# A change to a kernel

A Trainium2 kernel in raw Bass. Each change is traced through the code before it is run; then its result is given, and at the end why.

## The inputs

The reference program's inputs, by name, type and shape:

~~~text
x: float32 [6250, 128]
src: int32 [200000]
dst: int32 [200000]
edge_attr_64: float32 [200000, 64]
L0_gnn_W_e: float32 [64, 128]
L0_gnn_b_e: float32 [128]
L0_gnn_eps: float32 [1]
L0_gnn_W1: float32 [128, 256]
L0_gnn_b1: float32 [256]
L0_gnn_gamma: float32 [256]
L0_gnn_beta: float32 [256]
L0_gnn_W2: float32 [256, 128]
L0_gnn_b2: float32 [128]
L1_gnn_W0: float32 [128, 128]
L1_gnn_b0: float32 [128]
L1_gnn_W1: float32 [128, 128]
L1_gnn_b1: float32 [128]
L1_gnn_W2: float32 [128, 128]
L1_gnn_b2: float32 [128]
~~~

## The kernel

This version passes the check below. Parts that the changes do not touch are left out, as marked.

~~~python
from contextlib import ExitStack
import concourse.bass as bass
from concourse import mybir
F32 = mybir.dt.float32
F32R = mybir.dt.float32r
BF16 = mybir.dt.bfloat16
F16 = mybir.dt.float16
U8 = mybir.dt.uint8
I32 = mybir.dt.int32
ALU = mybir.AluOpType
ACT = mybir.ActivationFunctionType
AX_X = mybir.AxisListType.X
P = 128
J = 8
GE = P * J
W = 72
R = 4
D = 10
XB = 5
RB = 16
RE = 3
RING = 5
SLOTS = 4
TC = J + 2
FLAG_STEP = 20
PC = 7
CB = 50
BY_DVE = 4
WIDE = 2
TOP12 = -4096
MAGIC = 12582912.0
FREE_COL = 500
IN_TABLE = "the tables hold offsets of these banks and blocks, made from node numbers below N"
def cdiv(a, b):
    return -(-a // b)
def build(nc, E, x_flat, x_rows, x_cols, src_slots, src_chunks, dst_rows, dst_slots, dst_chunks, edge_cols, we_rows, par_cols,
          w1_rows, w2_rows, wg_rows, b2_row, out):
    N, F = out.shape
    FE = edge_cols.shape[1]
    H = w1_rows.shape[1]
    NT = cdiv(N, P)
    NP = NT * P
    NL = N - (NT - 1) * P
    KW = cdiv(N, W)
    NA = max(NP, KW * W) + W
    G = cdiv(E, GE)
    GF = E // GE
    REST = E - GF * GE
    TP = REST // J
    G1 = G - P
    CH = G * J
    NCHK = cdiv(E, P)
    HC = NT * D
    NBLK = N // D
    PIECES = NT // PC
    NCB = cdiv(NBLK, CB)
    LASTC = (NBLK - CB * (NCB - 1)) * D
    NB = cdiv(N, 512)
# ... lines 59 to 62 left out
    hws = nc.dram_tensor("hws_scratch", (NP, F), F32)
    x1s = nc.dram_tensor("x1_spill", (NP, F), F32)
    tscr = nc.dram_tensor("table_scratch", (2 * P, 5 * J), I32)
    adj = nc.dram_tensor("adjacency", (P, NBLK + 8, HC), U8)
    with ExitStack() as ctx:
        def sb(name, shape, dt=F32):
            return ctx.enter_context(nc.sbuf_tensor(name, shape, dt))
        def sem(name):
            return ctx.enter_context(nc.semaphore(name))
        def here():
            return cdiv(nc.sbuf_base, 32) * 32
# ... lines 74 to 90 left out
        flag_i = sb("flag_i", [1, 2], I32)
        csum = sb("csum", [P, 2, NCB * PIECES])
        dinv_c = sb("dinv_c", [P, NT])
        stats = sb("stats", [P, NT, 6])
        stat2 = sb("stat2", [P, 2, NB, 6])
        mv = sb("mv", [P, NT, 2])
        rstd = sb("rstd", [P, NT])
        shift = sb("shift", [P, NT])
        bn = sb("bn", [P, 2, 4])
        gmm = sb("gmm", [P, 2, 3])
        blocks = sb("blocks", [P, 2, TC + J])
        cid = sb("cid", [P, 2, TC])
        over = sb("over", [P, 2, TC])
        small = sb("small", [P, 3, 2, J])
        fin = sb("fin", [P, 2, J])
        back = sb("back", [P, 2, J])
        tenth = sb("tenth", [P, 2, 2, J])
        fifth = sb("fifth", [P, 2, J])
        odd = sb("odd", [P, 2, J])
        bank = sb("bank", [P, 4, 2, J])
        wrap = sb("wrap", [P, 4, 2, J])
        basei = sb("basei", [1, G], I32)
        dead_at = here()
        iota_c = sb("iota_c", [P, 2 * HC], F16)
        idx = sb("idx", [P, G, J], I32)
        rel = sb("rel", [P, G, J])
        key = sb("key", [P, CH])
        low2 = sb("low2", [P, CH], F16)
        tab = sb("tab", [3, G * 2 * J], I32)
        work = sb("work", [P, 8160])
        xn_at = here()
        xn = sb("xn", [P, NT, F])
        dead_end = nc.sbuf_base
        acc_at = here()
        acc = sb("acc", [P, 2, NA])
        z_at = here()
        z = sb("z", [P, 2, NP])
        hT = z[:, 0, :]
        dinv_r = acc[:, 1, 0:NP]
        zf = z[:, :, :].rearrange("p a n -> p (a n)")
        gath = work[:, 0:R * J * F].rearrange("p (r j f) -> p r j f", r=R, j=J)
        eaT = work[:, 4096:4096 + RE * J * P].rearrange("p (r j e) -> p r j e", r=RE, j=J)
        onehot = sb("onehot", [P, 2, J, W])
        dst_r = zf[:, 0:2 * TC * P].rearrange("p (t c e) -> p t c e", t=2, c=TC).bitcast(I32)
        dst_c = zf[:, 2560:2560 + CH].bitcast(I32)
        src_c = zf[:, 4128:4128 + CH].bitcast(I32)
        dst_s = zf[:, 5696:5696 + CH].rearrange("p (g j) -> p g j", j=J).bitcast(I32)
        raw_q = zf[:, 7264:7264 + CH]
        raw_hi = zf[:, 8832:8832 + CH].bitcast(I32)
        diag = zf[:, 10400:10400 + 2 * P].rearrange("p (t e) -> p t e", t=2)
        tabi = zf[:, 10656:10656 + 10 * J].rearrange("p (t k) -> p t k", t=2).bitcast(I32)
        hot = zf[:, 0:RB * HC].bitcast(BF16).rearrange("p (r n) -> p r n", r=RB)
        lows = zf[:, RB * HC:RB * HC + 2 * J * P // 2].bitcast(BF16).rearrange("p (s q n) -> p s q n", s=2, q=J)
        full_at = 4096 + RE * J * P
        full = work[:, full_at:full_at + SLOTS * HC // 2].bitcast(U8).rearrange("p (s n) -> p s n", s=SLOTS)
        wide_at = dead_at
        rowt_at = cdiv(wide_at + WIDE * PC * CB * D * 4, 32) * 32
        halves_at = rowt_at + 2 * 2 * 2048
        halves = nc.alloc_sbuf_tensor_at("halves", [P, 2, NT, F], F32R, offset=halves_at)
        rowt = nc.alloc_sbuf_tensor_at("rowt", [P, 2, 512], F32, offset=rowt_at)
        cut = nc.alloc_sbuf_tensor_at("cut", [P, 2, 512], F32, offset=rowt_at + 4096)
        wide = nc.alloc_sbuf_tensor_at("wide", [P, WIDE, PC, CB * D], F32R, offset=wide_at)
        counts = [nc.alloc_sbuf_tensor_at(f"counts{i}", [P, CB, HC], U8, offset=at)
                  for i, at in enumerate((acc_at, z_at + NP * 4))]
        x1b = z[:, 1, :].rearrange("p (t f) -> p t f", t=NT)
        assert halves_at + 2 * NT * F * 4 <= dead_end and CB * HC <= NP * 4
        psE0 = ctx.enter_context(nc.psum_tensor("psE0", [P, J, P], F32))
        psA = ctx.enter_context(nc.psum_tensor("psA", [P, 5, 512], F32))
        psS = ctx.enter_context(nc.psum_tensor("psS", [P, 512], F32))
        psT0 = psA[:, 4, :]
        psE = [psE0, psA[:, 0:2, :].rearrange("p b (a e) -> p (b a) e", e=P)]
        psT = [psT0, psA[:, 2, :]]
        ring = psA[:, :, :].rearrange("p b n -> p (b n)")
        win = psS[:, 0:2 * W].rearrange("p (a w) -> p a w", a=2)
        x_in = sem("x_in")
        idx_in = sem("idx_in")
        cols_in = sem("cols_in")
        dst_in = sem("dst_in")
        slots_in = sem("slots_in")
        chunks_in = sem("chunks_in")
        we_in = sem("we_in")
        cols_par_in = sem("cols_par_in")
        base_ok = sem("base_ok")
        base_mm = sem("base_mm")
        par_in = sem("par_in")
        const_ok = sem("const_ok")
        passed = sem("passed")
        step = sem("step")
        ident_ok = sem("ident_ok")
        eps_ok = sem("eps_ok")
        bad_ok = sem("bad_ok")
        low_ok = sem("low_ok")
        rel_ok = sem("rel_ok")
        col_mm = sem("col_mm")
        agg0_ok = sem("agg0_ok")
        deg0_ok = sem("deg0_ok")
        tab_ok = sem("tab_ok")
        tab_out = sem("tab_out")
        tab_in = sem("tab_in")
        ea_in = [sem(f"ea_in{i}") for i in range(RE)]
        rows_in = [sem(f"rows_in{i}") for i in range(R)]
        edge_mm = sem("edge_mm")
        sum_ok = sem("sum_ok")
        msg_ok = sem("msg_ok")
        hot_ok = sem("hot_ok")
        win_mm = sem("win_mm")
        win_added = sem("win_added")
        chunk_ok = sem("chunk_ok")
        chunk_mm = sem("chunk_mm")
        evac_ok = sem("evac_ok")
        stored = [sem(f"stored{i}") for i in range(SLOTS)]
        mlp_mm = sem("mlp_mm")
        z_ok = sem("z_ok")
        bn_ok = sem("bn_ok")
        y_ok = sem("y_ok")
        o_mm = sem("o_mm")
        o_ok = sem("o_ok")
        x1_ok = sem("x1_ok")
        x1_out = sem("x1_out")
        x1_back = sem("x1_back")
        ln_stat = sem("ln_stat")
        ln_var = sem("ln_var")
        ln_dev = sem("ln_dev")
        ln_inv = sem("ln_inv")
        ln_ok = sem("ln_ok")
        bias_ok = sem("bias_ok")
        dev_c = sem("dev_c")
        dev_r = sem("dev_r")
        inv_r = sem("inv_r")
        var_ok = sem("var_ok")
        dev_ok = sem("dev_ok")
        col_ok = sem("col_ok")
        root_ok = sem("root_ok")
        t_mm = sem("t_mm")
        t_ok = sem("t_ok")
        over_ok = sem("over_ok")
        over_mm = sem("over_mm")
        flag_ok = sem("flag_ok")
        a_in = [sem(f"a_in{k}") for k in range(2)]
        wide_ve = sem("wide_ve")
        wide_act = sem("wide_act")
        wide_used = sem("wide_used")
        wide_used2 = sem("wide_used2")
        d_cut = sem("d_cut")
        d_high = sem("d_high")
        d_hw = sem("d_hw")
        d_taken = sem("d_taken")
        d_split = sem("d_split")
        d_mm = sem("d_mm")
        d_out = sem("d_out")
        d_h = sem("d_h")
        f_mm = sem("f_mm")
        f_ok = sem("f_ok")
        out_in = sem("out_in")
        N_CONST = 8
        N_PAR = 4
        POOLE = [mybir.EngineType.Pool]
        SPE = [mybir.EngineType.SP]
        ACTE = [mybir.EngineType.Activation]
        PEE = [mybir.EngineType.PE]
        DVEE = [mybir.EngineType.DVE]
        STEP_E, STEP_O, STEP_C, STEP_V, STEP_S = range(5)
        def number(engines, ap, low, high):
            return nc.values_load(ap, engines=engines, min_val=low, max_val=high,
                                  skip_runtime_bounds_check_because=IN_TABLE)
        def numbers(engines, ap, low, high):
            return nc.values_load_multi_w_load_instructions(ap, engines=engines, min_val=low, max_val=high,
                                                            skip_runtime_bounds_check_because=IN_TABLE)[1]
        def apart(eng):
            eng.sem_inc(passed, 1)
        def either(eng, engines, k, general_path):
            eng.wait_ge(flag_ok, k + 1)
            general = number(engines, flag_i[0:1, k:k + 1], 0, 1)
            with eng.If(general):
                general_path(eng)
            with eng.Else():
                apart(eng)
        def size(g):
            return P if g < GF else TP
        def unit(lay, b, c):
            return (lay * NCB + b) * PIECES + c
        def alone(q):
            return WIDE <= q % (NCB * PIECES) < PIECES
        def shares_ve(q):
            return sum(not alone(k) for k in range(q + 1))
        def ready_after(c):
            return min((PC * c + PC - 1) // 4 + 1, NB4 - 1)
        def blocks_in(b):
            return min(CB, NBLK - CB * b)
        def widen(q, b, t0, t1):
            nb = blocks_in(b)
            to = wide[:, q % WIDE, t0:t1, 0:nb * D].rearrange("p a (k d) -> p a k d", d=D)
            c = q % PIECES
            fro = counts[b_slot(q)][:, 0:nb, D * (PC * c + t0):D * (PC * c + t1)].rearrange("p k (a d) -> p a k d", d=D)
            return to, fro
        def b_slot(q):
            return (q // PIECES) % 2
        def load_ea(sp, g):
            if g >= RE:
                sp.wait_ge(edge_mm, g - RE + 1)
            sp.dma_start(eaT[0:FE, g % RE, :, :], edge_cols[g, :, :, :]).then_inc(ea_in[g % RE], 16)
# ... lines 292 to 299 left out
        def general_index_loads(sp, sems, with_src):
            sp.dma_start(g_dst, dst_slots[:, :, :]).then_inc(sems["dst"], 16)
            if with_src:
                sp.dma_start(idx[:, :, :], src_slots[:, :, :]).then_inc(sems["idx"], 16)
        def general_groups(eng, body):
            with eng.Fori(0, GF) as g:
                body(g, P)
            body(GF, TP)
        def general_stage(act, sems, at, g, n):
            act.wait_ge(sems["done"], at * KW + g * KW + 1)
            act.activation(g_stage[0:n, :], idx[0:n, bass.ds(g, 1), :].rearrange("p a j -> p (a j)"), ACT.Copy
                           ).then_inc(sems["stage"], 1)
        def general_gather(gp, sems, table, at, g, n):
            gp.wait_ge(sems["stage"], at + g + 1)
            apart(gp)
            for j in range(J):
                gp.indirect_dma_start(g_rows[0:n, j, :], None, table, bass.IndirectOffsetOnAxis(ap=g_stage[0:n, j:j + 1], axis=0)
                                      ).then_inc(sems["rows"], 16)
        def general_window_mm(pe, sems, at, g, n, degrees):
            with pe.Fori(0, KW) as k:
                pe.wait_ge(sems["hot"], at * KW + g * KW + k + 1)
                pe.wait_ge(sems["done"], at * KW + g * KW + k + 1)
                for j in range(J):
                    mm = pe.matmul(psS[:, 0:W], g_rows[0:n, j, :], onehot[0:n, 0, j, :], start=(j == 0), stop=(j == J - 1))
                if degrees:
                    high = onehot[0:n, 0, :, :].bitcast(BF16).rearrange("p j (w h) -> p j w h", h=2)
                    for j in range(J):
                        mm = pe.matmul(psS[:, W:2 * W], ones_b[0:n, :], high[:, j, :, 1], start=(j == 0), stop=(j == J - 1))
                mm.then_inc(sems["mm"], 1)
# ... lines 329 to 343 left out
        def general_sum_sp(sp):
            general_index_loads(sp, sem_s, False)
            sp.wait_ge(win_added, G)
            sp.dma_start(acc[:, 0, 0:NP], x_cols[:, :]).then_inc(sem_s["cols"], 16)
            def body(g, n):
                sp.wait_ge(sem_s["done"], g * KW + 1)
                part = edge_cols[bass.ds(g, 1), :, :, :].rearrange("a k j p -> k (a j p)")
                sp.dma_start(eaT[0:FE, 0, :, :].rearrange("k j p -> k (j p)"), part).then_inc(sem_s["ea"], 16)
            general_groups(sp, body)
        def general_sum_pool(gp):
            general_groups(gp, lambda g, n: general_gather(gp, sem_s, x_flat[:, :], 0, g, n))
        def general_sum_act(act):
            def body(g, n):
                general_stage(act, sem_s, 0, g, n)
                act.wait_ge(sem_s["sum"], g + 1)
                act.activation(g_rows[0:n, :, :], g_rows[0:n, :, :], ACT.Relu).then_inc(sem_s["msg"], 1)
            general_groups(act, body)
        def general_sum_pe(pe):
            def body(g, n):
                pe.wait_ge(sem_s["ea"], 16 * g + 16)
                for j in range(J):
                    mm = pe.matmul(psE0[0:n, j, :], eaT[0:FE + 1, 0, j, 0:n], we[:, :], start=True, stop=True)
                mm.then_inc(sem_s["prod"], 1)
                pe.wait_ge(sem_s["msg"], g + 1)
                apart(pe)
                general_window_mm(pe, sem_s, 0, g, n, True)
            general_groups(pe, body)
            pe.wait_ge(sem_s["done"], G * KW + 1)
# ... lines 372 to 383 left out
            def body(g, n):
                ve.wait_ge(sem_s["rows"], 16 * J * g + 16 * J)
                ve.wait_ge(sem_s["prod"], g + 1)
                ve.tensor_tensor(g_rows[0:n, :, :], psE0[0:n, :, :], g_rows[0:n, :, :], ALU.add).then_inc(sem_s["sum"], 1)
                ve.wait_ge(sem_s["done"], g * KW + 1)
                general_window_add(ve, sem_s, 0, g, n, True)
            general_groups(ve, body)
            ve.wait_ge(sem_s["done"], G * KW + 1)
        def general_layers_sp(sp):
            general_index_loads(sp, sem_g, True)
            for lay in range(3):
                for b in range(NB4):
                    n = min(4, NT - 4 * b)
                    sp.wait_ge(sem_g["row"], lay * NB4 + (b + 1))
                    sp.dma_start(hws[4 * b * P:(4 * b + n) * P, :].rearrange("(t p) f -> p t f", p=P),
                                 xn[:, 4 * b:4 * b + n, :]).then_inc(sem_g["table"], 16)
            sp.wait_ge(sem_g["table"], 48 * NB4)
        def general_layers_pool(gp):
            for lay in range(3):
                gp.wait_ge(sem_g["table"], (lay + 1) * (16 * NB4))
                general_groups(gp, lambda g, n: general_gather(gp, sem_g, hws[:, :], lay * G, g, n))
        def general_layers_act(act):
            act.wait_ge(sem_g["idx"], 16)
            for lay in range(3):
                act.wait_ge(sem_g["acc0"], lay * NB + NB)
                general_groups(act, lambda g, n: general_stage(act, sem_g, lay * G, g, n))
                for b in range(NB):
                    n = min(512, NP - 512 * b)
                    act.wait_ge(sem_g["scaled"], lay * NB + (b + 1))
                    act.activation(hT[:, 512 * b:512 * b + n], acc[:, 0, 512 * b:512 * b + n], ACT.Relu,
                                   bias=bg[:, lay:lay + 1]).then_inc(sem_g["h"], 1)
                act.wait_ge(sem_g["h"], lay * NB + NB)
# ... lines 416 to 443 left out
                def body(g, n):
                    pe.wait_ge(sem_g["rows"], 16 * J * (lay * G) + 16 * J * g + 16 * J)
                    apart(pe)
                    general_window_mm(pe, sem_g, lay * G, g, n, False)
# ... lines 448 to 465 left out
                    if lay > 0 and b == 0:
                        ve.wait_ge(sem_g["table"], lay * 16 * NB4)
                    ve.tensor_tensor(xn[:, 4 * b:4 * b + n, :], psT[b % 2][:, 0:P * n].rearrange("p (a e) -> p a e", a=n),
                                     dinv_c[:, 4 * b:4 * b + n].unsqueeze(2).to_broadcast([P, n, F]), ALU.mult
                                     ).then_inc(sem_g["row"], 1)
                for b in range(NB):
                    n = min(512, NP - 512 * b)
                    ve.wait_ge(sem_g["self"], lay * NB + (b + 1))
                    ve.tensor_tensor(acc[:, 0, 512 * b:512 * b + n], psE[b % 2][:, 0:4, :].rearrange("p a e -> p (a e)")[:, 0:n],
                                     dinv_r[:, 512 * b:512 * b + n], ALU.mult).then_inc(sem_g["acc0"], 1)
                ve.wait_ge(sem_g["acc0"], lay * NB + NB)
                apart(ve)
                general_groups(ve, lambda g, n: general_window_add(ve, sem_g, lay * G, g, n, False))
                ve.wait_ge(sem_g["done"], (lay + 1) * G * KW + 1)
                for b in range(NB):
                    n = min(512, NP - 512 * b)
                    ve.tensor_tensor(acc[:, 0, 512 * b:512 * b + n], acc[:, 0, 512 * b:512 * b + n],
                                     dinv_r[:, 512 * b:512 * b + n], ALU.mult).then_inc(sem_g["scaled"], 1)
                ve.wait_ge(sem_g["h"], lay * NB + NB)
        block = ctx.enter_context(nc.Block())
        @block.sync
        def _(sp):
            sp.dma_start(idx[:, :, :], src_slots[:, :, :]).then_inc(idx_in, 16)
            for g in range(RE):
                load_ea(sp, g)
            sp.wait_ge(tab_ok, 1)
            sp.dma_start(tscr[:, :].rearrange("(t p) k -> p t k", p=P), tabi[:, :, :]).then_inc(tab_out, 16)
            sp.wait_ge(tab_out, 16)
            sp.dma_start(tab[0:2, :].rearrange("r (g i) -> r g i", i=2 * J),
                         tscr[0:G, 0:4 * J].rearrange("g (r i) -> r g i", i=2 * J)).then_inc(tab_in, 16)
            sp.dma_start(tab[2:3, 0:G * J].rearrange("r (g i) -> r g i", i=J),
                         tscr[0:G, 4 * J:5 * J].rearrange("g (r i) -> r g i", r=1)).then_inc(tab_in, 16)
            sp.wait_ge(tab_in, 32)
            def store(p, at):
                sp.wait_ge(evac_ok, 2 * p + 2)
                if p >= 1:
                    sp.wait_ge(stored[(p - 1) % SLOTS], 16 * ((p - 1) // SLOTS + 1))
                sp.dma_start(adj[:, bass.ds(at, 2), :].rearrange("p a n -> p (a n)"), full[:, p % SLOTS, :]
                             ).then_inc(stored[p % SLOTS], 16)
            for s in range(G):
                if s + RE < G:
                    load_ea(sp, s + RE)
                at = numbers(SPE, tab[2:3, J * s:J * s + J], 0, NBLK + 6)
                for i in range(J // 2):
                    store(J // 2 * s + i, at[2 * i])
            either(sp, SPE, 0, general_sum_sp)
            for i in range(SLOTS):
                sp.wait_ge(stored[i], 16 * ((J // 2 * G + SLOTS - 1 - i) // SLOTS))
            for lay in range(3):
                for b in range(NCB):
                    q = unit(lay, b, 0)
                    if lay == 0 and b == 0:
                        sp.wait_ge(mlp_mm, NB)
                    elif lay == 0 and b == 1:
                        for r in range(NB4):
                            n = min(4, NT - 4 * r)
                            sp.wait_ge(x1_ok, r + 1)
                            sp.dma_start(x1s[4 * r * P:(4 * r + n) * P, :].rearrange("(t p) f -> p t f", p=P),
                                         xn[:, 4 * r:4 * r + n, :]).then_inc(x1_out, 16)
                        sp.wait_ge(o_mm, NB4)
                    if q >= 2 * PIECES:
                        sp.wait_ge(wide_ve, shares_ve(q - PIECES - 1))
                        sp.wait_ge(wide_act, q - PIECES)
                    nb = blocks_in(b)
                    sp.dma_start(counts[b_slot(q)][:, 0:nb, :], adj[:, CB * b + 1:CB * b + 1 + nb, :]).then_inc(a_in[b_slot(q)], 16)
            sp.wait_ge(wide_ve, shares_ve(unit(2, NCB - 2, PIECES - 1)))
            sp.wait_ge(wide_act, unit(2, NCB - 1, 0))
            sp.dma_start(x1b[:, :, :], x1s[:, :].rearrange("(t p) f -> p t f", p=P)).then_inc(x1_back, 16)
            either(sp, SPE, 1, general_layers_sp)
            for b in range(NB4):
                n = min(4, NT - 4 * b)
                sp.wait_ge(f_ok, min(4 * (b + 1), NT))
                if b < NB4 - 1:
                    sp.dma_start(out[4 * b * P:4 * (b + 1) * P, :].rearrange("(t p) f -> p t f", p=P),
                                 x1b[:, 4 * b:4 * b + n, :]).then_inc(out_in, 16)
                else:
                    sp.dma_start(out[(NT - 1) * P:N, :], x1b[0:NL, NT - 1, :]).then_inc(out_in, 16)
            sp.wait_ge(out_in, 16 * NB4)
        @block.gpsimd
        def _(gp):
            gp.iota(iota_c[:, :], [[1, 2 * HC]], base=0, channel_multiplier=0,
                    allow_small_or_imprecise_dtypes=True).then_inc(const_ok, 1)
            gp.iota(pid[:, :], [[1, 1]], base=0, channel_multiplier=1,
                    allow_small_or_imprecise_dtypes=True).then_inc(const_ok, 1)
            gp.iota(iota_w[:, :], [[1, W]], base=0, channel_multiplier=0,
                    allow_small_or_imprecise_dtypes=True).then_inc(const_ok, 1)
            gp.iota(cid[:, :, :], [[J * P, 2], [1, TC]], base=-1, channel_multiplier=J,
                    allow_small_or_imprecise_dtypes=True).then_inc(const_ok, 1)
            gp.memset(ones[:, :], 1.0).then_inc(const_ok, 1)
            gp.memset(ones_b[:, :], 1.0).then_inc(const_ok, 1)
            gp.memset(tiny[:, :], 1e-5).then_inc(const_ok, 1)
            gp.memset(csum[:, :, :], 0.0).then_inc(const_ok, 1)
            gp.memset(acc[:, 1, :], 0.0).then_inc(deg0_ok, 1)
            gp.memset(acc[:, 0, NP:NA], 0.0).then_inc(deg0_ok, 1)
            gp.wait_ge(idx_in, 16)
            gp.wait_ge(tab_ok, 1)
            for g in range(G):
                if g >= R:
                    gp.wait_ge(win_mm, g - R + 1)
                for j in range(J):
                    gp.indirect_dma_start(gath[0:size(g), g % R, j, :], None, x_flat[:, :],
                                          bass.IndirectOffsetOnAxis(ap=idx[0:size(g), g, j:j + 1], axis=0)
                                          ).then_inc(rows_in[g % R], 16)
            either(gp, POOLE, 0, general_sum_pool)
            either(gp, POOLE, 1, general_layers_pool)
        @block.scalar
        def _(act):
            act.dma_start(dst_r[:, :, :, :].rearrange("p t c e -> p t (c e)"), dst_rows[:, :, :]).then_inc(dst_in, 16)
            act.dma_start(we[:, :], we_rows[:, :]).then_inc(we_in, 16)
            act.dma_start(par[:, :], par_cols[:, :]).then_inc(cols_par_in, 16)
            act.dma_start(dst_c, dst_chunks[:, :]).then_inc(chunks_in, 16)
            act.dma_start(src_c, src_chunks[:, :]).then_inc(chunks_in, 16)
            act.dma_start(dst_s, dst_slots[:, :, :]).then_inc(slots_in, 16)
            act.dma_start(acc[:, 0, 0:NP], x_cols[:, :]).then_inc(cols_in, 16)
            act.dma_start(w1[:, :], w1_rows[:, :]).then_inc(par_in, 16)
            act.dma_start(w2[:, :, :], w2_rows[:, :, :]).then_inc(par_in, 16)
            act.dma_start(wg[:, :, :], wg_rows[:, :, :]).then_inc(par_in, 16)
            act.dma_start(b2r[:, :], b2_row.partition_broadcast(P)).then_inc(par_in, 16)
            act.dma_start(xn[:, :, :], x_rows[:, :, :]).then_inc(x_in, 16)
            def rectify(g):
                n = size(g)
                act.wait_ge(sum_ok, g + 1)
                act.activation(gath[0:n, g % R, :, :], gath[0:n, g % R, :, :], ACT.Relu).then_inc(msg_ok, 1)
            act.wait_ge(cols_par_in, 16)
            act.activation(one_eps[:, :], par[:, 9:10], ACT.Copy, bias=1.0).then_inc(eps_ok, 1)
            act.wait_ge(eps_ok, 1)
            act.wait_ge(cols_in, 16)
            act.activation(acc[:, 0, 0:NP], acc[:, 0, 0:NP], ACT.Copy, scale=one_eps[:, 0:1]).then_inc(agg0_ok, 1)
            rectify(0)
            def evacuate(p, at0, at1):
                act.wait_ge(chunk_mm, p + 1)
                if p >= SLOTS:
                    act.wait_ge(stored[p % SLOTS], 16 * (p // SLOTS))
                for i, at in enumerate((at0, at1)):
                    act.activation(full[:, p % SLOTS, HC * i:HC * i + HC], ring[:, bass.ds(at, HC)], ACT.Copy).then_inc(evac_ok, 1)
            act.wait_ge(tab_in, 32)
            for s in range(G):
                p = J // 2 * s
                row = 2 * J * s + J
                at = numbers(ACTE, tab[1:2, row:row + J], 0, 4 * 512)
                for i in range(J // 2):
                    if i == J // 4 and s + 1 < G:
                        rectify(s + 1)
                    evacuate(p + i, at[2 * i], at[2 * i + 1])
            either(act, ACTE, 0, general_sum_act)
            for b in range(NB):
                n = min(512, N - 512 * b)
                act.wait_ge(mlp_mm, b + 1)
                for h in range(2):
                    act.activation(z[:, h, 512 * b:512 * b + n], psE[b % 2][:, 4 * h:4 * h + 4, :].rearrange(
                        "p a e -> p (a e)")[:, 0:n], ACT.Identity, bias=cols[:, h:h + 1]).then_inc(z_ok, 1)
            act.wait_ge(bn_ok, 2)
            for h in range(2):
                act.activation(bn[:, h, 2:3], bn[:, h, 1:2], ACT.Sqrt, bias=tiny[:, 0:1]).then_inc(root_ok, 1)
            act.wait_ge(col_mm, 1)
            act.activation(dinv_c[:, :], psS[:, 0:NT], ACT.Sqrt, bias=1.0).then_inc(dev_c, 1)
            def rectified_bn(b):
                n = min(512, N - 512 * b)
                for h in range(2):
                    act.activation(z[:, h, 512 * b:512 * b + n], z[:, h, 512 * b:512 * b + n], ACT.Relu,
                                   bias=bn[:, h, 3:4], scale=bn[:, h, 2:3]).then_inc(y_ok, 1)
            def deviation(b):
                n = min(4, NT - 4 * b)
                act.wait_ge(ln_var, b + 1)
                act.activation(rstd[:, 4 * b:4 * b + n], mv[:, 4 * b:4 * b + n, 1], ACT.Sqrt, bias=tiny[:, 0:1]).then_inc(ln_dev, 1)
            def normalised(b):
                n = min(4, NT - 4 * b)
                act.wait_ge(ln_inv, b + 1)
                for t in range(4 * b, 4 * b + n):
                    ins = act.activation(xn[:, t, :], xn[:, t, :], ACT.Identity, bias=shift[:, t:t + 1], scale=rstd[:, t:t + 1])
                ins.then_inc(x1_ok, 1)
            act.wait_ge(bn_ok, 3)
            for b in range(NB4 + 2):
                if b < NB:
                    rectified_bn(b)
                if 1 <= b <= NB4:
                    deviation(b - 1)
                if b >= 2:
                    normalised(b - 2)
            def root_of_degrees(b):
                n = CB * D if b < NCB - 1 else LASTC
                part = dinv_r[:, CB * D * b:CB * D * b + n]
                act.activation(part, part, ACT.Sqrt, bias=1.0).then_inc(dev_r, 1)
            def widen_act(q, b):
                act.wait_ge(a_in[b_slot(q)], 16 * (q // PIECES // 2 + 1))
                if q >= WIDE:
                    if alone(q):
                        act.wait_ge(wide_used, q - WIDE + 1)
                    act.wait_ge(wide_used2, q - WIDE + 1)
                to, fro = widen(q, b, 0 if alone(q) else BY_DVE, PC)
                if q < NCB * PIECES:
                    act.activation(to, fro, ACT.Copy, accum_out=csum[:, 1, q:q + 1]).then_inc(wide_act, 1)
                else:
                    act.activation(to, fro, ACT.Copy).then_inc(wide_act, 1)
            def high_half(lay, b):
                n = min(4, NT - 4 * b)
                act.wait_ge(d_cut, lay * NB4 + b + 1)
                if b == 0 and lay == 0:
                    act.wait_ge(x1_out, 16 * NB4)
                elif b == 0:
                    act.wait_ge(d_mm, lay * NCB)
                act.activation(halves[:, 0, 4 * b:4 * b + n, :], cut[:, b % 2, 0:P * n].rearrange("p (a e) -> p a e", a=n),
                               ACT.Copy).then_inc(d_high, 1)
            def relu_out(lay, b):
                n = CB * D if b < NCB - 1 else LASTC
                act.wait_ge(d_out, lay * NCB + (b + 1))
                act.activation(hT[:, CB * D * b:CB * D * b + n], rowt[:, b % 2, 0:n], ACT.Relu, bias=bg[:, lay:lay + 1]
                               ).then_inc(d_h, 1)
# ... lines 674 to 701 left out
            def edge_product(g, j0, j1):
                n = size(g)
                if j0 == 0:
                    pe.wait_ge(ea_in[g % RE], 16 * (g // RE + 1))
                    if g >= 1:
                        pe.wait_ge(sum_ok, g)
                for j in range(j0, j1):
                    mm = pe.matmul(psE0[0:n, j, :], eaT[0:FE + 1, g % RE, j, 0:n], we[:, :], start=True, stop=True)
                if j1 == J:
                    mm.then_inc(edge_mm, 1)
# ... lines 712 to 773 left out
            def second_product(b):
                n = min(4, NT - 4 * b)
                pe.wait_ge(y_ok, min(2 * (b + 1), 2 * NB))
                if b >= 2:
                    pe.wait_ge(o_ok, b - 1)
                for t in range(4 * b, 4 * b + n):
                    m = min(P, N - P * t)
                    for h in range(2):
                        mm = pe.matmul(psT[b % 2][0:m, P * (t % 4):P * (t % 4) + P], z[:, h, P * t:P * t + m],
                                       w2[:, h, :], start=(h == 0), stop=(h == 1))
                mm.then_inc(o_mm, 1)
            def turned_rows(b):
                n = min(4, NT - 4 * b)
                pe.wait_ge(x1_ok, b + 1)
                if b >= 2:
                    pe.wait_ge(t_ok, b - 1)
                for t in range(n):
                    mm = pe.transpose(psE[b % 2][:, t, :], xn[:, 4 * b + t, :], ident[:, :])
                mm.then_inc(t_mm, 1)
# ... lines 793 to 799 left out
            def rows_times_weights(lay, b):
                n = min(4, NT - 4 * b)
                if lay > 0:
                    pe.wait_ge(d_h, (lay - 1) * NCB + min((512 * b + P * n - 1) // (CB * D), NCB - 1) + 1)
                if b >= 2:
                    pe.wait_ge(d_taken, lay * NB4 + (b - 1))
                for t in range(n):
                    mm = pe.matmul(psT[b % 2][:, P * t:P * t + P], hT[:, P * (4 * b + t):P * (4 * b + t) + P],
                                   wg[:, lay, :], start=True, stop=True)
                mm.then_inc(d_hw, 1)
# ... lines 810 to 849 left out
            pe.matmul(psS[:, 0:1], ones[:, :], flag[:, 2:3], start=True, stop=True)
            pe.transpose(psT0[0:1, 0:P], flag[:, 0:1], ident[:, :]).then_inc(over_mm, 1)
            pe.wait_ge(d_h, 3 * NCB)
            either(pe, PEE, 1, general_layers_pe)
            for b in range(NB4):
                n = min(4, NT - 4 * b)
                if b >= 2:
                    pe.wait_ge(o_ok, NB4 + b - 1)
                for t in range(n):
                    mm = pe.transpose(psT[b % 2][:, P * t:P * t + P], hT[:, P * (4 * b + t):P * (4 * b + t) + P],
                                      ident[:, :])
                mm.then_inc(f_mm, 1)
        @block.vector
        def _(ve):
            steps = [0]
            def link(ins):
                ins.then_inc(step, 1)
                steps[0] += 1
                ve.wait_ge(step, steps[0])
            ve.wait_ge(const_ok, N_CONST)
            link(ve.tensor_scalar(ident[:, :], iota_c[:, 0:P], pid[:, 0:1], None, ALU.is_equal))
            ve.tensor_copy(ident_r[:, :], ident[:, :]).then_inc(ident_ok, 1)
            link(ve.memset(psA[:, RING - 1, :], 0.0))
            link(ve.memset(eaT[FE:FE + 1, :, :, :], 1.0))
            first, top = blocks[:, :, 0:TC], blocks[:, :, TC:TC + J]
            here_, prev, nxt = first[:, :, 1:J + 1], first[:, :, 0:J], first[:, :, 2:J + 2]
            ve.wait_ge(dst_in, 16)
            link(ve.tensor_reduce(first, dst_r, AX_X, ALU.min))
            link(ve.tensor_reduce(top, dst_r[:, :, 1:J + 1, :], AX_X, ALU.max))
            link(ve.tensor_reduce(gmm[:, :, 0], here_, AX_X, ALU.min))
            link(ve.tensor_reduce(gmm[:, :, 1], top, AX_X, ALU.max))
            for t in range(2):
                ve.tensor_scalar(diag[:, t, :], ident[:, :], gmm[:, t, 0:1], None, ALU.mult).then_inc(base_ok, 1)
            link(ve.tensor_scalar(blocks[:, :, :], blocks[:, :, :], 0.1, -0.45, ALU.mult, ALU.add))
            link(ve.tensor_scalar(blocks[:, :, :], blocks[:, :, :], MAGIC, None, ALU.add))
            link(ve.tensor_scalar(blocks[:, :, :], blocks[:, :, :], -MAGIC, None, ALU.add))
            link(ve.tensor_scalar(over[:, :, :], cid[:, :, :], float(1 - NCHK), 0.0, ALU.add, ALU.max))
            link(ve.tensor_tensor(first, first, over[:, :, :], ALU.add))
            ahead, t1, t2 = (small[:, i, :, :] for i in range(3))
            link(ve.tensor_tensor(ahead, nxt, here_, ALU.subtract))
            link(ve.tensor_scalar(fin[:, :, :], ahead, 1.0, None, ALU.is_equal))
            link(ve.tensor_tensor(back[:, :, :], prev, here_, ALU.subtract))
            link(ve.tensor_scalar(back[:, :, :], back[:, :, :], -1.0, 0.0, ALU.max, ALU.min))
            link(ve.tensor_scalar(tenth[:, 0, :, :], here_, 0.2, -0.4, ALU.mult, ALU.add))
            link(ve.tensor_scalar(tenth[:, 1, :, :], here_, 0.5, -0.25, ALU.mult, ALU.add))
            link(ve.tensor_scalar(tenth[:, :, :, :], tenth[:, :, :, :], MAGIC, None, ALU.add))
            link(ve.tensor_scalar(tenth[:, :, :, :], tenth[:, :, :, :], -MAGIC, None, ALU.add))
            link(ve.scalar_tensor_tensor(fifth[:, :, :], tenth[:, 0, :, :], -float(RING), here_, ALU.mult, ALU.add))
            link(ve.scalar_tensor_tensor(odd[:, :, :], tenth[:, 1, :, :], 2.0, here_, ALU.mult, ALU.subtract))
            link(ve.tensor_tensor(bank[:, STEP_E, :, :], fifth[:, :, :], odd[:, :, :], ALU.subtract))
            link(ve.scalar_tensor_tensor(bank[:, STEP_O, :, :], odd[:, :, :], 1.0, fifth[:, :, :], ALU.add, ALU.add))
            link(ve.scalar_tensor_tensor(bank[:, STEP_C, :, :], back[:, :, :], 2.0, fifth[:, :, :], ALU.add, ALU.add))
            link(ve.scalar_tensor_tensor(bank[:, STEP_V, :, :], fin[:, :, :], RING - 1.0, fifth[:, :, :], ALU.add, ALU.add))
            link(ve.tensor_scalar(wrap[:, :, :, :], bank[:, :, :, :], float(RING), -float(RING), ALU.is_ge, ALU.mult))
            link(ve.tensor_tensor(bank[:, :, :, :], bank[:, :, :, :], wrap[:, :, :, :], ALU.add))
            link(ve.tensor_scalar(bank[:, :, :, :], bank[:, :, :, :], 512.0, None, ALU.mult))
            link(ve.tensor_scalar(bank[:, STEP_C, :, :], bank[:, STEP_C, :, :], float(FREE_COL), None, ALU.add))
            link(ve.tensor_copy(tabi[:, :, 0:4 * J].rearrange("p t (k j) -> p k t j", j=J), bank[:, :, :, :]))
            ve.tensor_tensor(tabi[:, :, 4 * J:5 * J], here_, fin[:, :, :], ALU.add).then_inc(tab_ok, 1)
            ve.wait_ge(chunks_in, 32)
            link(ve.tensor_scalar(raw_q, dst_c, 0.05, -0.475, ALU.mult, ALU.add))
            link(ve.tensor_scalar(raw_q, raw_q, MAGIC, None, ALU.add))
            link(ve.tensor_scalar(raw_q, raw_q, -MAGIC, None, ALU.add))
            link(ve.scalar_tensor_tensor(key[:, :], raw_q, -2.0 * D, dst_c, ALU.mult, ALU.add))
            link(ve.tensor_scalar(raw_q, key[:, :], float(D), float(HC - D), ALU.is_ge, ALU.mult))
            link(ve.tensor_tensor(key[:, :], key[:, :], raw_q, ALU.add))
            link(ve.tensor_scalar(raw_hi, src_c, 7, 0xFFFF, ALU.logical_shift_right, ALU.bitwise_and))
            link(ve.scalar_tensor_tensor(key[:, :], raw_hi, float(D), key[:, :], ALU.mult, ALU.add))
            link(ve.memset(key[P // 2:P, NCHK - 1:NCHK], -1.0))
            link(ve.memset(key[:, NCHK:CH], -1.0))
            link(ve.tensor_scalar(raw_hi, src_c, 0, P - 1, ALU.logical_shift_right, ALU.bitwise_and))
            link(ve.tensor_copy(low2[:, :], raw_hi))
            ve.wait_ge(slots_in, 16)
            ve.wait_ge(base_mm, 1)
            ve.tensor_copy(basei[:, :], psS[0:1, 0:G]).then_inc(rel_ok, 1)
            ve.tensor_tensor(rel[:, :, :], dst_s, psS[:, 0:G].unsqueeze(2).to_broadcast([P, G, J]), ALU.subtract
                             ).then_inc(rel_ok, 1)
            ve.wait_ge(rel_ok, 2)
            def find_bad():
                link(ve.tensor_tensor(t1, ahead, fin[:, :, :], ALU.not_equal))
                link(ve.tensor_tensor(t2, top, here_, ALU.subtract))
                link(ve.scalar_tensor_tensor(t1, t2, 1.0, t1, ALU.is_gt, ALU.add))
                own = cid[:, :, 1:J + 1]
                link(ve.tensor_scalar(t2, own, float(NCHK - 1), None, ALU.is_equal))
                link(ve.scalar_tensor_tensor(t2, here_, float(NBLK - 2), t2, ALU.is_lt, ALU.mult))
                link(ve.tensor_tensor(t1, t1, t2, ALU.add))
                link(ve.tensor_scalar(t2, own, 0.0, None, ALU.is_equal))
                link(ve.scalar_tensor_tensor(t2, here_, 0.0, t2, ALU.is_gt, ALU.mult))
                link(ve.tensor_tensor(t1, t1, t2, ALU.add))
                link(ve.tensor_reduce(flag[:, 0:1], t1.rearrange("p t j -> p (t j)"), AX_X, ALU.max))
                link(ve.tensor_tensor(gmm[:, :, 2], gmm[:, :, 1], gmm[:, :, 0], ALU.subtract))
                link(ve.tensor_scalar(gmm[:, :, 2], gmm[:, :, 2], float(W), None, ALU.is_ge))
                ve.tensor_reduce(flag[:, 1:2], gmm[:, :, 2], AX_X, ALU.max).then_inc(bad_ok, 1)
            def raise_flag():
                ve.wait_ge(over_mm, 1)
                ve.wait_ge(win_mm, FLAG_STEP + 1)
                link(ve.tensor_reduce(flag[0:1, 3:4], psS[0:1, 2 * P:3 * P], AX_X, ALU.max))
                link(ve.tensor_scalar(flag_i[0:1, 0:1], flag[0:1, 3:4], 0.0, None, ALU.is_gt))
            def add_rows(g):
                n = size(g)
                ve.wait_ge(rows_in[g % R], 16 * J * (g // R + 1))
                ve.wait_ge(edge_mm, g + 1)
                ve.tensor_tensor(gath[0:n, g % R, :, :], psE0[0:n, :, :], gath[0:n, g % R, :, :], ALU.add).then_inc(sum_ok, 1)
            def window_hot(g):
                n = size(g)
                if g >= 2:
                    ve.wait_ge(win_mm, g - 1)
                ve.tensor_tensor(onehot[0:n, g % 2, :, :], rel[0:n, g, :].unsqueeze(2).to_broadcast([n, J, W]),
                                 iota_w[0:n, :].unsqueeze(1).to_broadcast([n, J, W]), ALU.is_equal).then_inc(hot_ok, 1)
            def low_hots(s):
                if s >= 2:
                    ve.wait_ge(chunk_mm, J // 2 * (s - 1))
                ve.tensor_tensor(lows[:, s % 2, :, :], low2[:, J * s:J * s + J].unsqueeze(2).to_broadcast([P, J, P]),
                                 iota_c[:, 0:P].unsqueeze(1).to_broadcast([P, J, P]), ALU.is_equal).then_inc(low_ok, 1)
            def chunk_hot(k):
                if k >= RB:
                    ve.wait_ge(chunk_mm, (k - RB) // 2 + 1)
                if k % J == 0:
                    ve.wait_ge(low_ok, k // J + 1)
                ve.tensor_scalar(hot[:, k % RB, :], iota_c[:, :], key[:, k:k + 1], None, ALU.is_equal).then_inc(chunk_ok, 1)
            def add_window(g, at):
                ve.wait_ge(win_mm, g + 1)
                ve.tensor_tensor(acc[:, :, bass.ds(at, W)], win, acc[:, :, bass.ds(at, W)], ALU.add).then_inc(win_added, 1)
            def base_of(g):
                return number(DVEE, basei[0:1, g:g + 1], 0, N - 1)
            add_rows(0)
            window_hot(0)
            low_hots(0)
            for i in range(J):
                chunk_hot(i)
            ve.wait_ge(agg0_ok, 1)
            ve.wait_ge(deg0_ok, 2)
            for s in range(G):
                at = base_of(s)
                if s + 1 < G:
                    add_rows(s + 1)
                    window_hot(s + 1)
                    low_hots(s + 1)
                    for i in range(4):
                        chunk_hot(J * (s + 1) + i)
                if s >= 1:
                    ve.wait_ge(win_added, s)
                if s == FLAG_STEP:
                    raise_flag()
                add_window(s, at)
                if s == 6:
                    find_bad()
                if s == 8:
                    ve.wait_ge(x_in, 16)
                    ve.wait_ge(par_in, 16 * N_PAR)
                    for t0, t1, m in ((0, NT - 1, P), (NT - 1, NT, NL)):
                        ins = ve.tensor_tensor(xn[0:m, t0:t1, :], xn[0:m, t0:t1, :],
                                               b2r[0:m, :].unsqueeze(1).to_broadcast([m, t1 - t0, F]), ALU.add)
                    ins.then_inc(bias_ok, 1)
                if s + 1 < G:
                    for i in range(4, J):
                        chunk_hot(J * (s + 1) + i)
            ve.wait_ge(win_added, G)
            ve.engine_nop().then_inc(flag_ok, 1)
            either(ve, DVEE, 0, general_sum_ve)
            for b in range(NB):
                n = min(512, N - 512 * b)
                ve.wait_ge(z_ok, 2 * (b + 1))
                for h in range(2):
                    ve.bn_stats(stat2[:, h, b, :], z[:, h, 512 * b:512 * b + n]).then_inc(step, 1)
                    steps[0] += 1
            ve.wait_ge(step, steps[0])
            for h in range(2):
                ve.bn_aggr(bn[:, h, 0:2], stat2[:, h, :, :].rearrange("p b s -> p (b s)")).then_inc(bn_ok, 1)
            ve.wait_ge(root_ok, 2)
            for h in range(2):
                link(ve.reciprocal(bn[:, h, 2:3], bn[:, h, 2:3]))
                link(ve.tensor_tensor(bn[:, h, 2:3], bn[:, h, 2:3], cols[:, 2 + h:3 + h], ALU.mult))
                link(ve.tensor_tensor(bn[:, h, 3:4], bn[:, h, 0:1], bn[:, h, 2:3], ALU.mult))
                link(ve.tensor_tensor(bn[:, h, 3:4], cols[:, 4 + h:5 + h], bn[:, h, 3:4], ALU.subtract))
            ve.engine_nop().then_inc(bn_ok, 1)
            ve.wait_ge(dev_c, 1)
            ve.reciprocal(dinv_c[:, :], dinv_c[:, :]).then_inc(col_ok, 1)
            def normalise(turn_, rows_, done):
                for t in range(NT):
                    ve.bn_stats(stats[:, t, :], rows_[:, t, :]).then_inc(step, 1)
                for t in range(NT):
                    ve.wait_ge(step, steps[0] + NT)
                    ve.bn_aggr(mv[:, t, :], stats[:, t, :]).then_inc(step, 1)
                steps[0] += 2 * NT
                ve.wait_ge(step, steps[0])
                ve.engine_nop().then_inc(var_ok, 1)
                ve.wait_ge(dev_ok, turn_ + 1)
                link(ve.reciprocal(rstd[:, :], rstd[:, :]))
                for t in range(NT):
                    ve.tensor_scalar(rows_[:, t, :], rows_[:, t, :], mv[:, t, 0:1], rstd[:, t:t + 1], ALU.subtract,
                                     ALU.mult).then_inc(done, 1)
            def residual_and_moments(b):
                n = min(4, NT - 4 * b)
                m = P if b < NB4 - 1 else NL
                part = xn[0:m, 4 * b:4 * b + n, :]
                ve.wait_ge(o_mm, b + 1)
                ve.tensor_tensor(part, psT[b % 2][0:m, 0:P * n].rearrange("p (a e) -> p a e", a=n), part, ALU.add
                                 ).then_inc(o_ok, 1)
                ve.wait_ge(o_ok, b + 1)
                for t in range(4 * b, 4 * b + n):
# ... lines 1051 to 1055 left out
            def inverse(b):
                n = min(4, NT - 4 * b)
                ve.wait_ge(ln_dev, b + 1)
                ve.reciprocal(rstd[:, 4 * b:4 * b + n], rstd[:, 4 * b:4 * b + n]).then_inc(ln_ok, 1)
                ve.wait_ge(ln_ok, b + 1)
                ve.scalar_tensor_tensor(shift[:, 4 * b:4 * b + n], mv[:, 4 * b:4 * b + n, 0], -1.0, rstd[:, 4 * b:4 * b + n],
                                        ALU.mult, ALU.mult).then_inc(ln_inv, 1)
            def take_turned(b):
                n = min(4, NT - 4 * b)
                ve.wait_ge(t_mm, b + 1)
                ve.tensor_copy(hT[:, 512 * b:512 * b + P * n], psE[b % 2][:, 0:n, :].rearrange("p a e -> p (a e)")
                               ).then_inc(t_ok, 1)
# ... lines 1068 to 1076 left out
            def inverse_root(b):
                n = CB * D if b < NCB - 1 else LASTC
                part = dinv_r[:, CB * D * b:CB * D * b + n]
                ve.wait_ge(dev_r, b + 1)
                ve.reciprocal(part, part).then_inc(inv_r, 1)
            def widen_ve(q, b):
                ve.wait_ge(a_in[b_slot(q)], 16 * (q // PIECES // 2 + 1))
                if q >= WIDE:
                    ve.wait_ge(wide_used, q - WIDE + 1)
                to, fro = widen(q, b, 0, BY_DVE)
                if q < NCB * PIECES:
                    ve.tensor_scalar(to, fro, 1.0, None, ALU.mult, ALU.add, accum_out=csum[:, 0, q:q + 1]).then_inc(wide_ve, 1)
                else:
                    ve.tensor_copy(to, fro).then_inc(wide_ve, 1)
# ... lines 1091 to 1112 left out
            def scale_out(lay, b):
                n = CB * D if b < NCB - 1 else LASTC
                if lay == 0:
                    ve.wait_ge(inv_r, b + 1)
                ve.wait_ge(d_mm, lay * NCB + (b + 1))
                if b >= 2:
                    ve.wait_ge(d_h, lay * NCB + (b - 1))
                ve.tensor_tensor(rowt[:, b % 2, 0:n], psE[b % 2][:, 0:4, :].rearrange("p a e -> p (a e)")[:, 0:n],
                                 dinv_r[:, CB * D * b:CB * D * b + n], ALU.mult).then_inc(d_out, 1)
# ... lines 1122 to 1160 left out
def kernel(**inputs):
# ... lines 1162 to 1171 left out
    src, dst = (np.concatenate([a, np.tile(a[-64:], cdiv(more, 64))[:more]]) for a in (src, dst))
    attr = np.concatenate([attr, np.zeros((more, attr.shape[1]), attr.dtype)])
    x = np.concatenate([x, np.zeros((tiles * P - n, f), x.dtype)])
    ends = np.concatenate([np.tile(dst[:1], P), dst, np.tile(dst[-64:], ((2 * P - groups) * GE + P) // 64)])
# ... lines 1176 to 1178 left out
    laid = dict(x_flat=x, x_rows=x.reshape(tiles, P, f).transpose(1, 0, 2), x_cols=x.T,
# ... lines 1180 to 1184 left out
                par_cols=np.concatenate([weight[k].reshape(-1, P).T for k in ("L0_gnn_b1", "L0_gnn_gamma", "L0_gnn_beta",
                                                                              "L1_gnn_b0", "L1_gnn_b1", "L1_gnn_b2")]
                                        + [np.tile(weight["L0_gnn_eps"], (P, 1))], axis=1),
# ... lines 1188 to 1190 left out
    for name, value in laid.items():
        arrays[f"in_{name}"] = np.ascontiguousarray(value)
        args[name] = nc.dram_tensor(f"in_{name}", arrays[f"in_{name}"].shape,
                                    mybir.dt.from_np(arrays[f"in_{name}"].dtype), kind="ExternalInput").ap()
    out = nc.dram_tensor("out_0", (n, f), F32, kind="ExternalOutput").ap()
# ... lines 1196 to 1199 left out
~~~

## The check

Each version is built for the chip and then run in the instruction-level simulator with its race detector on. The run must end, and the outputs must be finite and agree with the reference within bounds. A version can fail by a data race, a semaphore race, a deadlock, NaN or inf, wrong values, a read of memory that it has not written, or a refusal by the build. The simulator fills memory that was never written with NaN and refuses most reads of bytes that still belong to an earlier tile. The race detector takes semaphore waits and drains, with what follows from them, as order. Queue order serves between TensorE's matmuls and transposes, except in the row-tile case below; on another engine it does not order a compute instruction's write after an earlier compute instruction's read, whatever the distance. It also counts as data races, when nothing orders them, two engines on one PSUM bank and 32-partition quadrant, reads included; two matmuls from different row tiles of one tiling mode into one bank and quadrant; and two Pool instructions in which different Q7 cores both read or both write the same 16 partitions, the cores being counted from each operand's start partition. A wait on an engine's compute instruction covers its earlier compute instructions. Most reads of SBUF or PSUM bytes last written under another tensor's name are refused, padding included.

## Change 1, to the kernel above

~~~diff
--- before.py
+++ after.py
@@ -563,6 +563,9 @@
                 if g >= R:
                     gp.wait_ge(win_mm, g - R + 1)
                 for j in range(J):
+                    if J * g + j >= 2:
+                        k = J * g + j - 2
+                        gp.wait_ge(rows_in[k // J % R], 16 * (J * (k // J // R) + k % J + 1))
                     gp.indirect_dma_start(gath[0:size(g), g % R, j, :], None, x_flat[:, :],
                                           bass.IndirectOffsetOnAxis(ap=idx[0:size(g), g, j:j + 1], axis=0)
                                           ).then_inc(rows_in[g % R], 16)
~~~

### Trace

1. The diff has one hunk, in the Pool gather loop. For every gather with running number T = J*g + j >= 2, it adds a wait on `rows_in[k // J % R]` for `16 * (J * (k // J // R) + k % J + 1)`, where k = T - 2. It touches the four semaphores `rows_in0..3` and the Python name `k`. No buffer, bank, shape or increment changes; gathers still write `gath[.., g % R, j, :]` and still increment `rows_in[g % R]` by 16.

2. Indices. CH = 4128 - 2560 = 1568 from the `dst_c` and `src_c` views, so G = 196 and T runs from 0 to 1567. With J = 8 and R = 4:
 - T=0 and T=1: no wait.
 - T=2: k=0, `rows_in[0]` >= 16.
 - T=3: k=1, `rows_in[0]` >= 32.
 - T=8 (g=1, j=0): k=6, `rows_in[0]` >= 112.
 - T=9: k=7, `rows_in[0]` >= 128.
 - T=10: k=8, `rows_in[1]` >= 16.
 - T=34 (g=4, j=2): k=32, `rows_in[0]` >= 16*(8+0+1) = 144.
 - T=1567: k=1565, group 195, j=5, `rows_in[3]` >= 16*(8*48+6) = 6240.
 Each threshold equals the total of all gathers on that semaphore up to and including k. The arithmetic is therefore right if gathers complete in order.

3. Can the new waits hang? Gather k is issued two gathers before the wait, on the same queue, and its completion needs nothing later. The old wait `gp.wait_ge(win_mm, g - R + 1)` still stands ahead at g >= 4. It needs window product g-R, whose rows came from gathers of group g-4, all issued long before. At g=4, T=32 waits for k=30 on `rows_in[3]` >= 112, and group 3 is already issued. The largest total on one semaphore is 16*8*49 = 6272, as before. No cycle arises.

4. Which increments can meet the wait at T=2? Pool has issued gather 0 and gather 1, both with `.then_inc(rows_in[g % R], 16)` at g=0, so both on `rows_in[0]`. No wait stands between those two issues. The threshold is 16, while the two gathers together supply 32. Does anything order gather 1's increments after gather 0's? Both are SWDGE DMAs on one queue. The Trainium skill's DMA page states that the SDMA engines finish independently, and that when two DMAs in flight share a semaphore a wait on an intermediate multiple of 16 can pass before the earlier one has landed, because the later one's early completions fill the count. Queue order alone does not order these two gathers' increments. So gather 1, or a mixture of both, can meet the wait meant for gather 0.

5. Does the pattern persist? At T=3, gather 0 is not truly known to be done, and gathers 1 and 2 are in flight. The threshold is 32 out of a possible 48, so any two of the three can meet it. At T=5 the threshold is 64, with gathers 0 to 4 issued supplying 80. In a middle group, at T=34, gathers 32 and 33 are issued on `rows_in[0]`: base 128, threshold 144, possible 160. The same ambiguity occurs again.

6. Which of the added waits are sound? At T=9 the threshold is 128 on `rows_in[0]`; group 0 supplies exactly 128 and gather 8 goes to `rows_in[1]`, so only the full set meets it. That one closes. For T=8, threshold 112 is open to gathers 0..7, so it does not close. Six intermediate waits on group 0's own gathers lie at T=2..7, plus the one at T=8.

7. Does an older consumer wait suffer? `add_rows` waits on `rows_in[g % R]` for `16 * J * (g // R + 1)`, the full eight gathers. The next increments on that semaphore come only after `win_mm` for group g, which follows the messages and so follows that wait. These waits stay unambiguous, and the data in `gath` remains ordered for the Vector add. Values, NaN and buffer reuse are unchanged.

8. Neighbours: `idx` is read only after `gp.wait_ge(idx_in, 16)` and `tab_ok`, unchanged. The bodies of general_sum_ve, general_layers_ve and general_layers_pe are partly left out, but they lie after this loop and use other semaphores in the printed lines. The name `k` is not used later in the Pool block. A wait on Pool is a legal instruction.

9. Weighing: no data consumer loses an order, and no hang or wrong value follows. The new waits take partial values of a semaphore that two unordered gathers increment, first at T=2 on `rows_in[0]` >= 16. That ambiguity is in the program on every schedule and is met at the start of the loop. The forecast is a semaphore race at the added wait. The remaining doubt is only whether completions on the one Pool queue are counted as ordered, which the skill's statement speaks against.

Verdict before the run: it fails with a semaphore race (chance of passing: 10 in 100).

### Result

The version failed with a semaphore race.

~~~text
SemaphoreRace: Pool (I-8023) waits for semaphore $128 rows_in0 >= 16, which can be met by Pool (I-8017) (incremented it to 16) and also by Pool (I-8020) (incremented it to 32): on hardware the wait may pass after either.
~~~

## Trying a fix

Step 4 found this: the Pool wait I-8023 is T=2's `rows_in0 >= 16`, and I-8017 and I-8020 are gathers 0 and 1. Splitting each ring semaphore by parity of j leaves one gather per semaphore in flight and keeps the two-gather window; `add_rows` must await both halves.

~~~diff
--- before.py
+++ after.py
@@ -189,5 +189,5 @@
         tab_in = sem("tab_in")
         ea_in = [sem(f"ea_in{i}") for i in range(RE)]
-        rows_in = [sem(f"rows_in{i}") for i in range(R)]
+        rows_in = [sem(f"rows_in{i}") for i in range(2 * R)]
         edge_mm = sem("edge_mm")
         sum_ok = sem("sum_ok")
@@ -566,8 +566,8 @@
                     if J * g + j >= 2:
                         k = J * g + j - 2
-                        gp.wait_ge(rows_in[k // J % R], 16 * (J * (k // J // R) + k % J + 1))
+                        gp.wait_ge(rows_in[2 * (k // J % R) + k % 2], 16 * (J // 2 * (k // J // R) + k % J // 2 + 1))
                     gp.indirect_dma_start(gath[0:size(g), g % R, j, :], None, x_flat[:, :],
                                           bass.IndirectOffsetOnAxis(ap=idx[0:size(g), g, j:j + 1], axis=0)
-                                          ).then_inc(rows_in[g % R], 16)
+                                          ).then_inc(rows_in[2 * (g % R) + j % 2], 16)
             either(gp, POOLE, 0, general_sum_pool)
             either(gp, POOLE, 1, general_layers_pool)
@@ -951,5 +951,6 @@
             def add_rows(g):
                 n = size(g)
-                ve.wait_ge(rows_in[g % R], 16 * J * (g // R + 1))
+                for i in range(2):
+                    ve.wait_ge(rows_in[2 * (g % R) + i], 16 * (J // 2) * (g // R + 1))
                 ve.wait_ge(edge_mm, g + 1)
                 ve.tensor_tensor(gath[0:n, g % R, :, :], psE0[0:n, :, :], gath[0:n, g % R, :, :], ALU.add).then_inc(sum_ok, 1)
~~~

At gather T the awaited semaphore holds only increments up to gather T-2, because the next gather of that parity is issued after the wait. Each threshold is therefore the full total issued on it. `add_rows` awaits 64 per group on both halves, and reuse still follows `win_mm`. The risks are four more semaphores and a use of `rows_in` in a left-out line. Both look small, since the printed lines hold a complete producer and consumer pair. Chance of passing: 90 in 100.

The patched version passed the check.

The run confirms that one gather per semaphore closes the race and that `add_rows` still gets its rows. The patched version was not run on a chip. The patch cures the fault and gives up neither the two-gather window nor any order. It spends four more semaphores. The forecast left open a use of `rows_in` in a left-out line; the pass shows no such use failing. The printed lines show no other place to mend.

## Why change 1 failed

The deciding rule is in the Trainium skill's DMA page: a DMA's parts finish independently, so with two in flight on one semaphore an intermediate count does not say which has landed.

Before the change, the one printed wait on `rows_in`, in `add_rows`, asked for all eight gathers of a turn, and the next turn's increments came only after `win_mm`.

On a chip the early pass could really occur, but in the failing version it would only let more gathers overlap. The code still holds the Vector add until all eight have landed, so no data is harmed (not run).

The trace in hindsight. Steps 4 and 5 decided it and hold. The recount agrees: 144 against a possible 160 at T=34, 6240 at T=1567, and a final total of 6272. Step 7 rightly kept the `add_rows` wait out of the fault. The result settles step 9's doubt whether completions on the one Pool queue count as ordered: they do not. G = 196 in step 2 was inferred from the spacing of the `zf` views, and the finding does not need it. The patched version's pass fits step 3's finding that throttling by two gathers cannot hang.

To carry over. When a change adds waits that throttle DMAs, list every DMA that can be in flight on that semaphore at each wait. If the count already on the semaphore and what they can add together exceed the threshold, and the surplus increments are not ordered after the ones the wait counts, the wait does not identify one of them, even when all come from one queue.
